# A change to a kernel

A Trainium2 kernel in Tile for eight cores. Each change is traced through the code before it is run; then its result is given, and at the end why.

## The inputs

From the reference program:

~~~python
kernel_name = 'mk_vit_tower_d1_tok_img512_r4_b00faf'
~~~

The reference program's inputs, by name, type and shape, before any split over the cores:

~~~text
x: bfloat16 [128, 2, 104, 104]
L0_tok_gamma: bfloat16 [10, 104, 104]
L0_tok_beta: bfloat16 [10, 104, 104]
L0_tok_W: bfloat16 [128, 10, 8, 8]
L0_tok_b: bfloat16 [128]
L0_attn_Wq: bfloat16 [128, 128]
L0_attn_bq: bfloat16 [128]
L0_attn_Wv: bfloat16 [128, 128]
L0_attn_bv: bfloat16 [128]
L0_attn_hyperplanes: bfloat16 [17, 5]
L0_ffn_ln1_g: bfloat16 [128]
L0_ffn_ln1_b: bfloat16 [128]
L0_ffn_Wq: bfloat16 [128, 128]
L0_ffn_bq: bfloat16 [128]
L0_ffn_Wk: bfloat16 [128, 128]
L0_ffn_bk: bfloat16 [128]
L0_ffn_Wv: bfloat16 [128, 128]
L0_ffn_bv: bfloat16 [128]
L0_ffn_Wo: bfloat16 [128, 128]
L0_ffn_bo: bfloat16 [128]
L0_ffn_gate_W: bfloat16 [128, 8]
L0_ffn_gate_b: bfloat16 [8]
L0_ffn_W1: bfloat16 [8, 128, 512]
L0_ffn_b1: bfloat16 [8, 512]
L0_ffn_W2: bfloat16 [8, 512, 128]
L0_ffn_b2: bfloat16 [8, 128]
~~~

## The kernel

This version passes the check below. Parts that the changes do not touch are left out, as marked.

~~~python
import math
import numpy as np
import concourse.bass as bass
import concourse.tile as tile
from concourse import mybir
A = mybir.ActivationFunctionType
ALU = mybir.AluOpType
AX = mybir.AxisListType
F32 = mybir.dt.float32
F16 = mybir.dt.float16
BF = mybir.dt.bfloat16
SQ128 = 1.0 / math.sqrt(128.0)
CNT = 10 * 104 * 104
GROUPS = ((0, 1), (2, 3), (4, 5), (6,), (7,))
NTS = {2: 18, 1: 14}
NT = 18
def input_shard_spec():
    return {"x": (("core_a", "core_b", "hbm"), None, None, None)}
def _consts():
    c16 = {}
    c16["ident"] = np.eye(128)
    ones = np.zeros((128, 128))
    ones[0] = 1
    c16["ones"] = ones
    m1 = np.eye(128)
    m1[127] = -1
    m1[:, 127] = 0
    c16["m1"] = m1
    c16["U"] = np.triu(np.ones((128, 128)), 1)
    c16["all1"] = np.ones((128, 128))
    c32, c32b = {}, {}
    p = np.arange(128)
    k4 = (p % 8) % 4
    wa, wc = (k4 == 0) * 1.0, (k4 == 3) * 1.0
    one = np.ones(128)
    c32["sw"] = np.stack([5 * one, -2 * one, -2 * wa, -2 * wc, wa, wc], 1)
    sel = np.zeros((128, 2, 104))
    for half in range(2):
        for b in range(8):
            for py in range(13):
                sel[(half * 8 + b) * 8:(half * 8 + b) * 8 + 8, half, py * 8 + b] = 1.0 / CNT
    c32["sel"] = sel.reshape(128, 208)
    bm = np.zeros((128, 8, 16))
    bm[p, p // 16] = 1
    c32b["bm"] = bm.reshape(128, 128)
    ev = ((p // 16) % 2 == 0) * 1.0
    c32b["par"] = np.stack([ev, 1 - ev], 1)
    c32b["tm"] = np.stack([(p >= 22) & (p < 63), (p >= 64) & (p < 106), p < 127], 1) * 1.0
    c32b["one"] = np.ones((128, 128))
    tv = c32b["tm"][:, 0] + c32b["tm"][:, 1]
    vm = np.stack([np.ones(128), tv, c32b["tm"][:, 2]] * 2, 1)
    c32b["vm"] = np.repeat(vm, 8, 1)
    c32b["neg"] = (vm - 1) * 8192.0
    c32b["slot"] = p[:, None] + 128.0 * np.arange(7)[None]
    c32b["tri"] = np.tile((64.0 * (np.arange(8)[None] < np.arange(8)[:, None])).reshape(1, 64), (128, 1))
    c32b["ktile"] = np.tile(np.repeat(64.0 * np.arange(NT), 8)[None], (128, 1))
    c32b["rev"] = np.tile(np.arange(8, 0, -1.0), (128, 6))
    return c16, c32, c32b
class K:
    pass
def kernel(tc, ins, outs):
    nc = tc.nc
    I = lambda n: ins["L0_" + n][tuple(slice(None) for _ in ins["L0_" + n].shape)]
    mm = nc.tensor.matmul
    V, S, P, T = nc.vector, nc.scalar, nc.gpsimd, nc.tensor
    import contextlib
    with contextlib.ExitStack() as es:
        cp = es.enter_context(tc.sbuf_pool(name="const", bufs=1))
        sp = es.enter_context(tc.sbuf_pool(name="work", bufs=2))
        ps = es.enter_context(tc.psum_pool(name="ps", bufs=2))
        def ps1(shape, dt, name):
            return ps.tile(shape, dt, name=name, tag="S", bufs=1)
        def psx(shape, dt, name):
            return ps.tile(shape, dt, name=name, tag="X", bufs=1)
        def pmm(shape, dt, name):
            return ps.tile(shape, dt, name=name, tag="mm", bufs=2)
        mh = cp.tile([128, 3], F32, name="mh")
        V.memset(mh[:], -0.5)
        def rpow(out, in_, eps, ex):
            P.tensor_scalar(out=out, in0=in_, scalar1=eps, scalar2=None, op0=ALU.add)
            P.tensor_tensor(out=out, in0=out, in1=ex, op=ALU.pow)
        c16, c32, c32b = _consts()
        def pack(d, np_dt, dt, nm):
            arr = np.concatenate([d[k] for k in d], 1).astype(np_dt)
            t = cp.tile([128, arr.shape[1]], dt, name=nm)
            nc.sync.dma_start(out=t[:], in_=nc.inline_tensor(np.ascontiguousarray(arr), name=nm + "_d")[:, :])
            o = 0
            r = {}
            for k in d:
                r[k] = (o, o + d[k].shape[1])
                o += d[k].shape[1]
            return lambda k, p0=0, p1=128: t[p0:p1, r[k][0]:r[k][1]]
        x = ins["x"]
        xg = sp.tile([128, 6032], BF, name="xg", tag="Pt", bufs=1)
        xs = xg[:, 0:2704]
        nc.sync.dma_start(out=xs, in_=x[:, :, :, :].rearrange("b c (k r) w -> (b c k) (r w)", r=26))
        xwt = sp.tile([128, 6912], BF, name="xwt", tag="stgC", bufs=1)
        xw = [xwt[0:104, 3328 * hf:3328 * hf + 3328].rearrange("p (c r w) -> p c r w", c=2, r=16) for hf in range(2)]
# ... lines 99 to 101 left out
        def load_x(hf):
            xv = x[8 * hf:8 * hf + 8, :, :, :]
            t = xwt[0:104, 3328 * hf:3328 * hf + 3328].rearrange("p (c r) -> p c r", c=2)
            for c in range(2):
                nc.sync.dma_start(out=t[8:96, c, :], in_=bass.AP(tensor=xv.tensor, offset=xv.offset + 10816 * c + 416, ap=[[832, 11], [21632, 8], [1, 1664]]))
            nc.sync.dma_start(out=xw[hf][0:8, :, 4:16, :], in_=xv[:, :, 0:12, :])
            nc.sync.dma_start(out=xw[hf][96:104, :, 0:12, :], in_=xv[:, :, 92:104, :])
        gbt = xg[0:65, 2704:6032].rearrange("p (a c r w) -> p a c r w", a=2, c=2, r=8)
        gb_raw = [gbt[:, 0], gbt[:, 1]]
        def load_gb(i, n):
            v = I(n)
            for c in range(2):
                nc.sync.dma_start(out=gb_raw[i][:, c].rearrange("p r w -> p (r w)"), in_=bass.AP(tensor=v.tensor, offset=v.offset + 10816 * c, ap=[[21632, 5], [832, 13], [1, 832]]))
        k16 = pack(c16, np.float16, F16, "k16")
        load_gb(0, "tok_gamma")
        load_x(0)
        k32a = pack(c32, np.float32, F32, "k32a")
        k32b = pack(c32b, np.float32, F32, "k32b")
        k32 = lambda k, *a: (k32a if k in c32 else k32b)(k, *a)
        cwr = cp.tile([128, 640], BF, name="cwr")
        nc.sync.dma_start(out=cwr[:], in_=I("tok_W").rearrange("e c r w -> e (c r w)"))
        load_gb(1, "tok_beta")
        W = {}
        for n in ("attn_Wq", "attn_Wv", "ffn_Wq", "ffn_Wk", "ffn_Wv", "ffn_Wo"):
            W[n] = cp.tile([128, 128], BF, name=n)
            nc.sync.dma_start(out=W[n][:], in_=I(n)[:, :])
        load_x(1)
        gw_w = cp.tile([128, 8], BF, name="gatew")
        nc.sync.dma_start(out=gw_w[:], in_=I("ffn_gate_W")[:, :])
        w1r = sp.tile([128, 8, 512], BF, name="w1r", tag="hid", bufs=1)
        wcat = cp.tile([128, 8, 1152], BF, name="wcat")
        RN = {}
        rows = cp.tile([1, 800], BF, name="rows")
        o = 0
        for n in ("tok_b", "attn_bv", "ffn_bo", "ffn_gate_b", "attn_bq", "ffn_bq", "ffn_bk"):
            ap = I(n)
            w = 8 if n == "ffn_gate_b" else 128
            RN[n] = (o, o + w)
            nc.sync.dma_start(out=rows[:, o:o + w], in_=ap.unsqueeze(0))
            o += w
        row = lambda n: rows[:, RN[n][0]:RN[n][1]]
        colb = cp.tile([128, 3], BF, name="colb")
        for i, n in enumerate(("ffn_ln1_g", "ffn_ln1_b", "ffn_bv")):
            nc.sync.dma_start(out=colb[:, i:i + 1], in_=I(n).unsqueeze(1))
        hyp = I("attn_hyperplanes")
        hy = cp.tile([128, 5], BF, name="hy")
        nc.sync.dma_start(out=hy[:], in_=bass.AP(tensor=hyp.tensor, offset=hyp.offset, ap=[[0, 8], [5, 16], [1, 5]]))
        hr = cp.tile([1, 5], BF, name="hr")
        nc.sync.dma_start(out=hr[:], in_=hyp[16:17, :])
        hbd = cp.tile([128, 8, 16], BF, name="hbd")
        V.memset(hbd[:], 0.0)
        V.tensor_tensor(out=hbd[:, :, 0:5], in0=k32("bm").rearrange("p (h y) -> p h y", h=8)[:, :, 0:5], in1=hy[:].unsqueeze(1).to_broadcast([128, 8, 5]), op=ALU.mult)
        hrow = cp.tile([1, 8, 16], BF, name="hrow")
        V.memset(hrow[:], 0.0)
        V.tensor_copy(hrow[:, :, 0:5], hr[:].unsqueeze(1).to_broadcast([1, 8, 5]))
        col = cp.tile([128, 3], F32, name="col")
        V.tensor_copy(col[:], colb[:])
        ident = k16("ident")
        identb = cp.tile([128, 128], BF, name="identb")
        V.tensor_copy(identb[:], ident)
        ones_row = k16("ones", 0, 1)
        sq = sp.tile([128, 2704], BF, name="sqs", tag="every", bufs=1)
        red = cp.tile([128, 2, 6], F32, name="red")
        xr = xs.rearrange("p (r w) -> p r w", w=104)
        qr = sq[:].rearrange("p (r w) -> p r w", w=104)
        def ecol(a):
            e = a[:, :, 0:4]
            return bass.AP(tensor=e.tensor, offset=e.offset, ap=[e.ap[0], e.ap[1], [100 * e.ap[2][0], 2], e.ap[2]])
        for n, f in enumerate((lambda a: a, ecol, lambda a: a[:, 0:4], lambda a: a[:, 22:26], lambda a: ecol(a[:, 0:4]), lambda a: ecol(a[:, 22:26]))):
            ii = f(xr)
            V.tensor_reduce(out=red[:, 0, n:n + 1], in_=ii, axis=AX.XYZ if len(ii.shape) == 4 else AX.XY, op=ALU.add)
            S.activation(f(qr), ii, A.Square, accum_out=red[:, 1, n:n + 1])
        wsum = cp.tile([128, 2], F32, name="wsum")
        V.tensor_tensor(out=red[:], in0=red[:], in1=k32("sw").unsqueeze(1).to_broadcast([128, 2, 6]), op=ALU.mult)
        V.tensor_reduce(out=wsum[:], in_=red[:], axis=AX.X, op=ALU.add)
        stp = pmm([104, 2, 2], F32, "stp")
        for hf in range(2):
            mm(stp[:, hf, :], lhsT=k32("sel")[:, 104 * hf:104 * hf + 104], rhs=wsum[:], start=True, stop=True)
        st = cp.tile([104, 2, 2], F32, name="st")
        V.tensor_copy(st[:], stp[:])
        imv = cp.tile([104, 3, 2], F32, name="imv")
        V.tensor_tensor(out=imv[:, 0, :], in0=st[:, :, 0], in1=st[:, :, 0], op=ALU.mult)
        V.tensor_tensor(out=imv[:, 0, :], in0=st[:, :, 1], in1=imv[:, 0, :], op=ALU.subtract)
        rpow(imv[:, 1, :], imv[:, 0, :], 1e-7, mh[0:104, 0:2])
        V.scalar_tensor_tensor(imv[:, 2, :], st[:, :, 0], -1.0, imv[:, 1, :], ALU.mult, ALU.mult)
        wt = cp.tile([128, 5, 128], BF, name="wt")
        pt = ps1([128, 5, 128], BF, "wtp")
        for s in range(5):
            T.transpose(pt[:, s, :], cwr[:, 128 * s:128 * s + 128], identb[:])
        S.copy(wt[:], pt[:])
        gT = cp.tile([128, 5, 13, 13], F16, name="gT")
        bT_ = cp.tile([128, 5, 170], BF, name="bT")
        V.memset(bT_[:, :, 169:170], 0.0)
        bT = bT_[:, :, 0:169].rearrange("k s (py px) -> k s py px", px=13)
        ar = sp.tile([128, 8832], F16, name="ar", tag="stgB", bufs=1)
# ... lines 197 to 204 left out
        gBt = sp.tile([128, 6912], F16, name="gBt", tag="stgA", bufs=1)
# ... lines 206 to 208 left out
        B1 = cp.tile([128, 3, 128], F32, name="B1")
# ... lines 210 to 217 left out
        bop = cp.tile([128, 128], F16, name="bop")
# ... lines 219 to 224 left out
        for n, bn in (("attn_Wq", "attn_bq"), ("ffn_Wq", "ffn_bq"), ("ffn_Wk", "ffn_bk")):
            t = cp.tile([128, 2, 2, 128], BF, name=n + "p")
            P.memset(t[:], 0.0)
            r = sp.tile([1, 2, 128], BF, name="rbp", tag="rbp")
# ... lines 229 to 237 left out
            bc = cp.tile([128, 2], F32, name=bn + "c")
# ... lines 239 to 243 left out
        thr = cp.tile([128, 1], F32, name="thr")
        V.tensor_scalar(out=thr[:], in0=pbb[:, 0:1], scalar1=-1.0, scalar2=None, op0=ALU.mult)
        bvt = cp.tile([128, 4, 128], F32, name="bvt")
# ... lines 247 to 250 left out
        nsq = cp.tile([128, 3, 8], F32, name="nsq")
        for i, (n, bn) in enumerate((("attn_Wq", "attn_bq"), ("ffn_Wq", "ffn_bq"), ("ffn_Wk", "ffn_bk"))):
            w2sq = sp.tile([128, 128], F32, name="w2sq", tag="w2sq")
            V.tensor_tensor(out=w2sq[:], in0=W[n][:], in1=W[n][:], op=ALU.mult)
            V.tensor_reduce(out=nsq[:, i], in_=w2sq[:].rearrange("p (h d) -> p h d", h=8), axis=AX.X, op=ALU.add)
            b2sq = sp.tile([1, 128], F32, name="b2sq", tag="b2sq")
            V.tensor_tensor(out=b2sq[:], in0=row(bn), in1=row(bn), op=ALU.mult)
            bs = sp.tile([1, 8], F32, name="bs", tag="bs")
# ... lines 259 to 262 left out
        nq = cp.tile([128, 3, 8], F32, name="nq")
        V.tensor_copy(nq[:], pn[:].rearrange("p (a h) -> p a h", a=3))
        V.tensor_tensor(out=nq[:, 1], in0=nq[:, 1], in1=nq[:, 2], op=ALU.add)
        nC = cp.tile([128, 2, 4], F32, name="nC")
# ... lines 267 to 270 left out
        for i in range(4):
            t = cp.tile([128, 4, 8, 17], F16, name=f"V{i}")
# ... lines 273 to 277 left out
        for i in range(4):
            t = cp.tile([128, 2, 3, 234], BF, name=f"E{i}")
# ... lines 280 to 283 left out
        hall = cp.tile([128, 8, 3, 128], F32, name="hall")
        yall = cp.tile([128, 8, 3, 128], BF, name="yall")
        Rall = cp.tile([128, 16, 24], F32, name="Rall")
        km7 = cp.tile([128, 1], F32, name="km7")
        V.memset(km7[:], -7.0)
        def tokenizer(hf):
            xn = ar[0:104, 0:3584].rearrange("p (c r w) -> p c r w", c=2, r=16)
            Y = ar[0:104, 3584:7168].rearrange("p (x u c r w) -> p x u c r w", x=14, u=2, c=2, r=8)
# ... lines 292 to 302 left out
            Pt = sp.tile([128, 5, 170, 8], F16, name="Pt", tag="Pt", bufs=1)
# ... lines 304 to 324 left out
        TL = lambda t, j: t[:, 106 * j:106 * j + 128]
        def lnstats(src):
            s6 = sp.tile([128, 3, 6], F32, name="s6", tag="s6")
            mv = sp.tile([128, 3, 2], F32, name="mv", tag="mv")
            for i in range(3):
                V.bn_stats(out=s6[:, i], in_=src[:, i])
            for i in range(3):
                V.bn_aggr(out=mv[:, i], in_=s6[:, i])
            rs = sp.tile([128, 3], F32, name="rs", tag="rs")
            rpow(rs[:], mv[:, :, 1], 1e-5, mh[:])
            return mv, rs
        def norm(eng, src, mv, rs, name):
            xn = sp.tile([128, 3, 128], F16, name=name, tag=name)
            for i in range(3):
                eng.tensor_scalar(out=xn[:, i], in0=src[:, i], scalar1=mv[:, i, 0:1], scalar2=rs[:, i:i + 1], op0=ALU.subtract, op1=ALU.mult)
            return xn
        def transp(xn, name, bufs=2, scale=None):
            pt = pmm([128, 340], F16, "ntp")
            for j in (1, 0, 2):
                T.transpose(TL(pt, j), xn[:, j], ident)
            xT = sp.tile([128, 340], F16, name=name, tag=name, bufs=bufs)
            if scale is None:
                V.tensor_copy(xT[:], pt[:])
            else:
                V.tensor_scalar(out=xT[:], in0=pt[:], scalar1=scale[0], scalar2=scale[1], op0=ALU.mult, op1=ALU.add)
            return xT
        def proj(n, bn, xT, name):
            pq = pmm([128, 2, 170], F32, "pq")
            for a in range(2):
                for b in range(2):
                    mm(pq[:, a], lhsT=Wp[n][:, a, b, :], rhs=xT[:, 170 * b:170 * b + 170], start=(b == 0), stop=(b == 1), skip_group_check=True)
            q = sp.tile([128, 2, 170], F16, name=name, tag=name)
            for a in range(2):
                S.activation(q[:, a], pq[:, a], A.Identity, bias=Bp[n][:, a:a + 1])
            return q
        def masked(q, name):
            t = sp.tile([128, 2, 384], F16, name=name, tag=name)
            for o0, c0, w, b in ((0, 0, 128, 0), (256, 42, 128, 1), (128, 106, 64, 0), (192, 0, 64, 1)):
                V.tensor_scalar(out=t[:, :, o0:o0 + w], in0=q[:, :, c0:c0 + w], scalar1=k32("par")[:, b:b + 1], scalar2=None, op0=ALU.mult)
            return t
# ... lines 365 to 378 left out
        def scores(*jobs):
            for s0, d0 in ((0, 0), (256, 169), (128, 338)):
                for dst, km, q, u in jobs:
                    for j in range(2):
                        g_ = 2 * (u % 2) + j
                        mm(dst[:, j, d0:d0 + 169], lhsT=km[32 * g_:32 * g_ + 32, u // 2, s0:s0 + 128], rhs=q[32 * g_:32 * g_ + 32, u // 2, 0:169], start=True, stop=True, skip_group_check=True, tile_position=(32 * g_, 0))
        def dotjob(r):
            st = prs[r // 4]
            d = psx([128, 2, 512], F32, "dot")
            return d, st.bm, st.bt, r % 4
        def same(d):
            smt = sp.tile([128, 2, 507], BF, name="sm", tag="sm")
            S.activation(smt[:], d[:, :, 0:507], A.Relu, bias=km7[:], scale=2.0)
            return smt
        def expo(sc, which, u, escale):
            E = Et[ecount[0] % 4]
            ecount[0] += 1
            S.activation(E[:, :, :, 0:169], sc[:, :, 0:507].rearrange("p j (s t) -> p j s t", s=3), A.Exp, bias=nC[:, which, u:u + 1], scale=escale)
            return E
        def av(po, E, u, v):
            for j in range(2):
                h = 2 * u + j
                f = E[:, j].rearrange("p s t -> p (s t)")
                for o, terms in ((0, ((0, 0), (468, 2))), (2, ((234 + 42, 1), (468 + 42, 3))), (1, ((106, 0), (234 - 64, 1), (468 + 106, 2), (468 - 64, 3)))):
                    for n, (c0, vs) in enumerate(terms):
                        mm(po[:, o, h, :], lhsT=f[:, c0:c0 + 128], rhs=v[:, vs, h, :], start=(n == 0), stop=(n == len(terms) - 1), skip_group_check=True)
        def divide(po, slot, dt, name):
            R = Rall[:, slot].rearrange("p (a h) -> p a h", a=3)
            V.reciprocal(R, po[:, :, :, 16])
            O = sp.tile([128, 3, 8, 16], dt, name=name, tag=name)
            V.tensor_tensor(out=O[:], in0=po[:, :, :, 0:16], in1=R.unsqueeze(3).to_broadcast([128, 3, 8, 16]), op=ALU.mult)
            return O[:].rearrange("p a h d -> p a (h d)")
        def ppo():
            return ps.tile([128, 3, 8, 17], F32, name="po", tag="po", bufs=2)
        class Pair:
            pass
        prs = [Pair() for _ in range(8)]
        def prep1(p):
            st = prs[p]
            h = hall[:, p]
            mv, rs = lnstats(h)
            yield
            xn = norm(P, h, mv, rs, "xn1")
            yield
            xT = transp(xn, "x1T")
            yield
            st.q = proj("attn_Wq", "attn_bq", xT, "q1")
            st.v1 = Vt[p % 2]
            vproj("attn_Wv", xT, True, st.v1)
            yield
            pbt = pmm([128, 340], F32, "pbt")
            mm(pbt[:], lhsT=hbd[:].rearrange("p h y -> p (h y)"), rhs=st.q[:].rearrange("p a t -> p (a t)"), start=True, stop=True)
            st.km = masked(st.q, "k1m")
            st.bt = sp.tile([128, 2, 170], F16, name="bt", tag="bt")
            V.tensor_scalar(out=st.bt[:].rearrange("p a t -> p (a t)"), in0=pbt[:], scalar1=thr[:], scalar2=0.5, op0=ALU.is_ge, op1=ALU.subtract)
            yield
            st.bm = masked(st.bt, "btm")
            yield
        def prep2(p):
            st = prs[p]
            h = hall[:, p]
            O = divide(st.po1, 2 * p, F32, "O1")
            yield
# ... lines 442 to 445 left out
            yield
            st.xT2 = transp(xn, "x2T", bufs=3)
            yield
            st.k2 = proj("ffn_Wk", "ffn_bk", st.xT2, "k2")
# ... lines 450 to 452 left out
            st.v2 = Vt[2 + p % 2]
            vproj("ffn_Wv", st.xT2, False, st.v2)
            yield
        def post2(p):
            st = prs[p]
            O = divide(st.po2, 2 * p + 1, F16, "O2")
            yield
            pt = pmm([128, 3, 128], F16, "otp")
            for i in range(3):
                T.transpose(pt[:, i], O[:, i], ident)
            OT = sp.tile([128, 3, 128], F16, name="OT", tag="OT")
            S.copy(OT[:], pt[:])
            yield
            pr2 = pmm([128, 3, 128], F32, "pr2")
            for j in range(3):
                mm(pr2[:, j], lhsT=TL(st.xT2, j), rhs=ident, start=True, stop=False, skip_group_check=True)
                mm(pr2[:, j], lhsT=ones_m, rhs=bop[:], start=False, stop=False, skip_group_check=True)
                mm(pr2[:, j], lhsT=OT[:, j], rhs=W["ffn_Wo"][:], start=False, stop=True, skip_group_check=True)
            mv, rs = lnstats(pr2)
            yield
            g_ = next(g for g in GROUPS if p in g)
            lead, off = prs[g_[0]], 3 * g_.index(p)
            if p == g_[0]:
                lead.Zg = sp.tile([128, 6, 128], F16, name="Zg", tag="Zg")
                lead.lg = sp.tile([128, 6, 8], F32, name="lg", tag="lg")
            z = lead.Zg[:, off:off + 3]
            for i in range(3):
                V.tensor_scalar(out=z[:, i], in0=pr2[:, i], scalar1=mv[:, i, 0:1], scalar2=rs[:, i:i + 1], op0=ALU.subtract, op1=ALU.mult)
            yield
            zT = transp(z, "zT")
            P.memset(z[:, :, 127:128], 1.0)
            pg = pmm([128, 3, 8], F32, "pg")
            for j in range(3):
                for k in range(2):
                    mm(pg[:, j], lhsT=TL(zT, j), rhs=gate_hl[:, k], start=(k == 0), stop=(k == 1), skip_group_check=True)
            V.tensor_tensor(out=lead.lg[:, off:off + 3], in0=pg[:], in1=gbB[:].unsqueeze(1).to_broadcast([128, 3, 8]), op=ALU.add)
            st.done = True
            yield
        ggw = cp.tile([128, 8], F32, name="ggw")
        V.tensor_scalar(out=ggw[:], in0=gw_w[:], scalar1=col[:, 0:1], scalar2=None, op0=ALU.mult)
        gate_hl = cp.tile([128, 2, 8], F16, name="gate_hl")
        V.tensor_copy(gate_hl[:, 0], ggw[:])
        V.tensor_tensor(out=gate_hl[:, 1], in0=ggw[:], in1=gate_hl[:, 0], op=ALU.subtract)
        pgb = pmm([128, 8], F32, "pgb")
        bcolB = cp.tile([128, 128], BF, name="bcolB")
        V.tensor_copy(bcolB[:], colb[:, 1:2].to_broadcast([128, 128]))
        mm(pgb[:], lhsT=bcolB[:], rhs=gw_w[:], start=True, stop=False)
        mm(pgb[:], lhsT=ones_row, rhs=row("ffn_gate_b"), start=False, stop=True)
        gbB = cp.tile([128, 8], F32, name="gbB")
        V.tensor_copy(gbB[:], pgb[:])
        AT = cp.tile([128, 128], BF, name="AT")
        V.tensor_scalar(out=AT[:], in0=k16("m1"), scalar1=col[:, 0:1], scalar2=None, op0=ALU.mult)
        V.tensor_copy(AT[:, 127:128], colb[:, 1:2])
        iota = cp.tile([128, 64 * NT], F16, name="iota")
        P.iota(iota[:], pattern=[[1, 64 * NT]], base=0, channel_multiplier=0, allow_small_or_imprecise_dtypes=True)
        e127 = cp.tile([1, 128], BF, name="e127")
        V.memset(e127[:], 0.0)
        V.memset(e127[:, 127:128], 1.0)
        b1r = sp.tile([1, 8, 512], BF, name="b1r", tag="every", bufs=1)
        def fold():
            P.memset(wcat[:, :, 1024:1152], 0.0)
            nc.gpsimd.dma_start(out=b1r[:], in_=I("ffn_b1").unsqueeze(0))
            nc.gpsimd.dma_start(out=w1r[:], in_=I("ffn_W1").rearrange("e d f -> d e f"))
            nc.gpsimd.dma_start(out=wcat[0:1, :, 1024:1152], in_=I("ffn_b2").unsqueeze(0))
            yield
            for e in range(8):
                nc.gpsimd.dma_start(out=wcat[:, e, 512:1024].rearrange("p (c d) -> p c d", c=4), in_=I("ffn_W2")[e].rearrange("(c p) d -> p c d", p=128))
            for e in range(8):
                pf = pmm([128, 512], F32, "pf")
                mm(pf[:], lhsT=AT[:], rhs=w1r[:, e], start=True, stop=False)
                mm(pf[:], lhsT=e127[:], rhs=b1r[:, e], start=False, stop=True)
                o = wcat[:, e, 0:512].bitcast(F16)
                if e % 2:
                    S.copy(o, pf[:])
                else:
                    V.tensor_copy(o, pf[:])
                yield
        def moe(gi):
            pairs = GROUPS[gi]
            nt = 3 * len(pairs)
            NT = NTS[len(pairs)]
            last = gi == len(GROUPS) - 1
            st = prs[pairs[0]]
            while not getattr(prs[pairs[-1]], "done", False):
                yield
            lg, Zg = st.lg[:, 0:nt], st.Zg
            sm = lambda n, *w: sp.tile([128, *w], F32, name=n, tag=n)
            c3 = lambda k, w: k32(k)[:, 0:nt * w]
            mx, gw, oh = sm("gmx", 6, 1)[:, 0:nt], sm("gw", 6)[:, 0:nt], sm("oh", 6, 8)[:, 0:nt]
            sx, ex = sm("gsx", 6, 1)[:, 0:nt], sm("ex", 6, 8)[:, 0:nt]
            f2 = lambda t: t.rearrange("p a b -> p (a b)")
            V.tensor_reduce(out=mx, in_=lg, axis=AX.X, op=ALU.max)
            V.tensor_tensor(out=lg, in0=lg, in1=mx.to_broadcast([128, nt, 8]), op=ALU.subtract)
            V.scalar_tensor_tensor(f2(oh), f2(lg), 0.0, c3("rev", 8), ALU.is_ge, ALU.mult)
            V.tensor_reduce(out=mx, in_=oh, axis=AX.X, op=ALU.max)
            V.tensor_tensor(out=oh, in0=oh, in1=mx.to_broadcast([128, nt, 8]), op=ALU.is_equal)
            oh16 = sp.tile([128, 6, 8], F16, name="oh16", tag="oh16")[:, 0:nt]
            V.tensor_tensor(out=f2(oh16), in0=f2(oh), in1=c3("vm", 8), op=ALU.mult)
            S.activation(ex, lg, A.Exp)
            pp = pmm([128, 7, 8], F32, "pp")
            mm(pp[:, 6], lhsT=k16("all1"), rhs=oh16[:, 0], start=True, stop=False, skip_group_check=True)
            for i in range(1, nt):
                mm(pp[:, 6], lhsT=k16("all1"), rhs=oh16[:, i], start=False, stop=(i == nt - 1), skip_group_check=True)
            mm(pp[:, 0:nt].rearrange("p a b -> p (a b)"), lhsT=k16("U"), rhs=f2(oh16), start=True, stop=False, skip_group_check=True)
            for i in range(nt - 1):
                mm(pp[:, i + 1:nt], lhsT=k16("all1"), rhs=oh16[:, i].unsqueeze(1).to_broadcast([128, nt - 1 - i, 8]), start=False, stop=(i == nt - 2), skip_group_check=True)
            tl, t8, bs, cum = sm("tl", 8), sm("t8", 8, 8), sm("base", 8), sm("cum", 8)
            V.tensor_scalar(out=tl[:], in0=pp[:, 6], scalar1=1.0 / 64, scalar2=0.4921875, op0=ALU.mult, op1=ALU.add)
            V.tensor_scalar(out=tl[:], in0=tl[:], scalar1=8388608.0, scalar2=8388608.0, op0=ALU.add, op1=ALU.subtract)
            V.tensor_tensor(out=t8[:], in0=tl[:].unsqueeze(1).to_broadcast([128, 8, 8]), in1=k32("tri").rearrange("p (a b) -> p a b", a=8), op=ALU.mult)
            V.tensor_reduce(out=bs[:], in_=t8[:], axis=AX.X, op=ALU.add)
            V.scalar_tensor_tensor(cum[:], tl[:], 64.0, bs[:], ALU.mult, ALU.add)
            eid = sp.tile([1, NT, 8], F32, name="eid", tag="eid")
            eidf, eidi = sp.tile([1, NT], F32, name="eidf", tag="eidf"), sp.tile([1, NT], mybir.dt.int32, name="eidi", tag="eidi")
            V.tensor_tensor(out=eid[:], in0=k32("ktile", 0, 1)[:, 0:8 * NT].rearrange("p (a b) -> p a b", a=NT), in1=cum[0:1].unsqueeze(1).to_broadcast([1, NT, 8]), op=ALU.is_ge)
            V.tensor_reduce(out=eidf[:], in_=eid[:], axis=AX.X, op=ALU.add)
            V.tensor_scalar(out=eidi[:], in0=eidf[:], scalar1=7.0, scalar2=None, op0=ALU.min)
            stg = []
            for c in range(3):
                stg.append(sp.tile([128, 6, 1152], BF, name=f"stg{c}", tag=("stgA", "stgB", "stgC")[c], bufs=1))
            for c in range(0, NT, 6):
                n = min(6, NT - c)
                _, evs = nc.values_load_multi_w_load_instructions(eidi[0:1, c:c + n], engines=[mybir.EngineType.SP], min_val=0, max_val=7, skip_runtime_bounds_check_because="computed as min(count, 7) of non-negative counts")
                for k in range(c, c + n):
                    nc.sync.dma_start(out=stg[k // 6][:, k % 6:k % 6 + 1, :], in_=wcat[:, bass.ds(evs[k - c], 1), :])
            while late:
                late.pop(0)()
            yield
            pos, posi = sm("pos", 6)[:, 0:nt], sp.tile([128, 6], mybir.dt.int32, name="posi", tag="posi")[:, 0:nt]
            pr_ = sm("prk", 6, 8)[:, 0:nt]
            V.tensor_tensor(out=pr_, in0=pp[:, 0:nt], in1=bs[:].unsqueeze(1).to_broadcast([128, nt, 8]), op=ALU.add)
            V.tensor_tensor(out=pr_, in0=pr_, in1=oh16, op=ALU.mult)
            V.tensor_reduce(out=pos, in_=pr_, axis=AX.X, op=ALU.add)
            if last:
                pB = pmm([128, 384], F32, "pB")
                for i in range(nt):
                    dg = sp.tile([128, 128], F16, name="dg", tag="dg")
                    V.tensor_scalar(out=dg[:], in0=ident, scalar1=pos[:, i:i + 1], scalar2=None, op0=ALU.mult)
                    mm(pB[:, 128 * i:128 * i + 128], lhsT=k16("all1"), rhs=dg[:], start=True, stop=True, skip_group_check=True)
            else:
                V.tensor_copy(posi, pos)
            posn = sm("posn", 6)[:, 0:nt]
            V.tensor_tensor(out=posn, in0=pos, in1=c3("neg", 1), op=ALU.add)
            yield
            Pmt = sp.tile([128, 6912], F16, name="Pm", tag="Pt", bufs=1)
            Pm = Pmt[:, 0:nt * 64 * NT].rearrange("p (i s) -> p i s", i=nt)
            for i in range(nt):
                V.tensor_scalar(out=Pm[:, i], in0=iota[:, 0:64 * NT], scalar1=posn[:, i:i + 1], scalar2=None, op0=ALU.is_equal)
                if i == 2 and nt == 6:
                    yield
            V.tensor_reduce(out=sx, in_=ex, axis=AX.X, op=ALU.add)
            V.reciprocal(gw, sx.rearrange("p a b -> p (a b)"))
            yield
            us = sp.tile([128, 1152], F16, name="us", tag="us", bufs=1)
            w = 384 if NT == 18 else 448
            for c in range(64 * NT // w):
                pu = pmm([128, 512], F32, "pu")
                for i in range(nt):
                    mm(pu[:, 0:w], lhsT=Zg[:, i], rhs=Pm[:, i, w * c:w * c + w], start=(i == 0), stop=(i == nt - 1))
                S.copy(us[:, w * c:w * c + w], pu[:, 0:w])
                yield
            if last:
                posB = Pmt[:, 2688:3072]
                S.copy(posB, pB[:])
                PT = Pmt[:, 3072:5760].rearrange("p (k s) -> p k s", k=7)
                for k in range(7):
                    V.tensor_scalar(out=PT[:, k], in0=posB, scalar1=k32("slot")[:, k:k + 1], scalar2=None, op0=ALU.is_equal)
            else:
                for _ in range(4):
                    yield
            ys = sp.tile([128, 9, 128], F16, name="ys", tag="ys", bufs=1)
            hid = sp.tile([128, 9, 2, 4, 64], F16, name="hid", tag="hid", bufs=1)
            ms = tc.manual_schedule(engines={mybir.EngineType.Activation})
            ms.__enter__()
            hpb = tc.high_priority(offset=800)
            hpb.__enter__()
            for k in range(0, NT, 2):
                ph = pmm([128, 2, 4, 64], F32, "ph")
                for t in range(2):
                    for c in range(4):
                        mm(ph[:, t, c], lhsT=stg[(k + t) // 6][:, (k + t) % 6, 128 * c:128 * c + 128].bitcast(F16), rhs=us[:, 64 * (k + t):64 * (k + t) + 64], start=True, stop=True, skip_group_check=True)
                S.activation(hid[:, k // 2], ph[:], A.Gelu_apprx_tanh)
            hpb.__exit__(None, None, None)
            ms.__exit__(None, None, None)
            yield
            for k in range(0, NT, 2):
                if k % 8 == 0:
                    py_ = pmm([128, 4, 128], F32, "py")
                for c in range(5):
                    for t in range(2):
                        w = stg[(k + t) // 6][:, (k + t) % 6, 512 + 128 * c:640 + 128 * c]
                        l = hid[:, k // 2, t, c, :] if c < 4 else k16("ones")[:, 0:64]
                        mm(py_[64 * t:64 * t + 64, (k // 2) % 4, :], lhsT=l, rhs=w, start=(c == 0), stop=(c == 4), skip_group_check=True)
                if k % 8 == 6 or k == NT - 2:
                    k0 = k // 8 * 4
                    V.tensor_copy(ys[:, k0:k // 2 + 1], py_[:, 0:k // 2 + 1 - k0])
                    if not last:
                        yield
            if last:
                yt = pmm([128, 3, 128], F32, "yt2")
                for i in range(nt):
                    for k in range(7):
                        mm(yt[:, i], lhsT=PT[:, k, 128 * i:128 * i + 128], rhs=ys[:, k], start=(k == 0), stop=(k == 6), skip_group_check=True)
            else:
                nc.sync.dma_start(out=ydr[gi][:, :].rearrange("(k p) d -> p k d", p=128), in_=ys[:, 0:NT // 2])
                yt = sp.tile([128, 6, 128], F16, name="yt", tag="yt", bufs=1)
                for i in range(nt):
                    P.indirect_dma_start(yt[:, i], None, ydr[gi][:, :], bass.IndirectOffsetOnAxis(ap=posi[:, i:i + 1], axis=0))
            yield
            for i in range(nt):
                p = pairs[i // 3]
                V.scalar_tensor_tensor(yall[:, p, i % 3], yt[:, i], gw[:, i:i + 1], hall[:, p, i % 3], ALU.mult, ALU.add)
            gather(pairs)
        ydr = [nc.dram_tensor(f"ydr{i}", [64 * NTS[len(g)], 128], F16) for i, g in enumerate(GROUPS)]
        ov = outs[0][:, :, :].rearrange("(r q b) t e -> r q (b t) e", r=8, b=2)
        late = []
        tail = Pair()
        def gather(pairs):
            if len(pairs) == 2 or not hasattr(tail, "t"):
                every = sp.tile([128, 8, 2, 3, 128], BF, name="every", tag="every", bufs=1)
            if len(pairs) == 1:
                if not hasattr(tail, "t"):
                    tail.t, tail.n = every, 0
                dst = tail.t[:, :, tail.n:tail.n + 1]
                tail.n += 1
            else:
                dst = every[:]
            n = len(pairs)
            with tc.collective(replica_groups=[list(range(8))], shared_outs=[dst], sems=1) as cc:
                (recv,) = cc.sems
                cc.remote_dma_broadcast_einops(dst.rearrange("p r q j e -> p r (q j e)"), yall[:, pairs[0]:pairs[0] + n].rearrange("p a i e -> p (a i e)"), remote_sem=recv, repeat="R p f -> S p R f")
                cc.wait_inc(recv, 16, acquire=[dst])
            def store():
                for q, p in enumerate(pairs):
                    for j, p0, p1, t0 in ((0, 0, 128, 0), (1, 22, 63, 128), (1, 64, 106, 169), (2, 0, 127, 211)):
                        nc.sync.dma_start(out=ov[:, p, t0:t0 + p1 - p0, :].rearrange("r p e -> p r e"), in_=dst[p0:p1, :, q, j, :])
            late.append(store)
        LAG = 8
        active = []
        front = []
        def add(it):
            active.append(it)
            return it
        def step(n=1):
            for _ in range(n):
                for it in list(active):
                    with tc.high_priority(offset=150) if it in front else contextlib.nullcontext():
                        try:
                            next(it)
                        except StopIteration:
                            active.remove(it)
        def run(it):
            with tc.high_priority(offset=150):
                for _ in it:
                    pass
            if it in active:
                active.remove(it)
# ... lines 710 to 713 left out
        def flush():
            for which, p, u, E in pend:
                st = prs[p]
                if u == 0:
                    setattr(st, which, ppo())
                av(getattr(st, which), E, u, st.v1 if which == "po1" else st.v2)
            pend.clear()
        d0 = dotjob(0)
        scores(d0)
        sm_next = same(d0[0])
        for r in range(4 * 8 + LAG):
            p1, u1 = divmod(r, 4)
            p2, u2 = divmod(r - LAG, 4)
            if r == 0:
                gens["t"] = add(tokenizer(1))
            if u1 == 0 and p1 + 1 < 8:
                if p1 + 1 == 4:
                    run(gens["t"])
                gens[1, p1 + 1] = add(prep1(p1 + 1))
                front.append(gens[1, p1 + 1])
            if p1 < 8 and u1 == 0 and p1 > 0:
                run(gens[1, p1])
            if 0 <= p2 < 8 and u2 == 0:
                run(gens[2, p2])
            new = []
            hp = tc.high_priority(offset=250)
            hp.__enter__()
            if p1 < 8:
                st = prs[p1]
                sc = ps1([128, 2, 512], F32, "sc1")
                jobs = [(sc, st.km, st.q, u1)]
                if r + 1 < 32:
# ... lines 746 to 748 left out
                scores(*jobs)
                V.scalar_tensor_tensor(sc[:, :, 0:507], sm_next[:], 30.0, sc[:, :, 0:507], ALU.add, ALU.mult)
                if r + 1 < 32:
                    sm_next = same(jobs[1][0])
            if 0 <= p2 < 8:
                st2 = prs[p2]
                sc2 = psx([128, 2, 512], F32, "sc2")
                scores((sc2, st2.km2, st2.q2, u2))
                new.append(("po2", p2, u2, expo(sc2, 1, u2, 0.25)))
            if p1 < 8:
                new.append(("po1", p1, u1, expo(sc, 0, u1, SQ128)))
            hp.__exit__(None, None, None)
            flush()
            if u1 == 0 and 1 <= p1 <= 8:
                gens[2, p1 - 1] = add(prep2(p1 - 1))
                front.append(gens[2, p1 - 1])
            if u2 == 0 and 1 <= p2:
                gens[3, p2 - 1] = add(post2(p2 - 1))
                for gi, g in enumerate(GROUPS):
                    if g[-1] == p2 - 1:
                        add(moe(gi))
            step(2)
            if r == 6:
                add(fold())
            pend.extend(new)
        flush()
        gens[3, 7] = add(post2(7))
        add(moe(len(GROUPS) - 1))
        while active:
            step(1)
        while late:
            late.pop(0)()
~~~

## The check

Each version is built for the chip and then run in the instruction-level simulator with its race detector on. The run must end, and the outputs must be finite and agree with the reference within bounds. A version can fail by a data race, a semaphore race, a deadlock, NaN or inf, wrong values, a read of memory that it has not written, or a refusal by the build. The simulator fills memory that was never written with NaN and refuses most reads of bytes that still belong to an earlier tile. Tile gives a tile its slot at its first write; tiles of one tag take their slots in the order in which the code first writes them, while other ready work may be reordered; a deadlock over slots is found when the kernel is built. The race detector takes semaphore waits and drains, with what follows from them, as order. Queue order serves between TensorE's matmuls and transposes, except in the row-tile case below; on another engine it does not order a compute instruction's write after an earlier compute instruction's read, whatever the distance. It also counts as data races, when nothing orders them, two engines on one PSUM bank and 32-partition quadrant, reads included; two matmuls from different row tiles of one tiling mode into one bank and quadrant; and two Pool instructions in which different Q7 cores both read or both write the same 16 partitions, the cores being counted from each operand's start partition. A wait on an engine's compute instruction covers its earlier compute instructions. Most reads of SBUF or PSUM bytes last written under another tensor's name are refused, padding included.

## Change 1, to the kernel above

~~~diff
--- before.py
+++ after.py
@@ -12,7 +12,7 @@
 SQ128 = 1.0 / math.sqrt(128.0)
 CNT = 10 * 104 * 104
 GROUPS = ((0, 1), (2, 3), (4, 5), (6,), (7,))
-NTS = {2: 18, 1: 14}
+SORTED = 3
 NT = 18
 def input_shard_spec():
     return {"x": (("core_a", "core_b", "hbm"), None, None, None)}
@@ -51,7 +51,6 @@
     vm = np.stack([np.ones(128), tv, c32b["tm"][:, 2]] * 2, 1)
     c32b["vm"] = np.repeat(vm, 8, 1)
     c32b["neg"] = (vm - 1) * 8192.0
-    c32b["slot"] = p[:, None] + 128.0 * np.arange(7)[None]
     c32b["tri"] = np.tile((64.0 * (np.arange(8)[None] < np.arange(8)[:, None])).reshape(1, 64), (128, 1))
     c32b["ktile"] = np.tile(np.repeat(64.0 * np.arange(NT), 8)[None], (128, 1))
     c32b["rev"] = np.tile(np.arange(8, 0, -1.0), (128, 6))
@@ -529,11 +528,9 @@
                 yield
         def moe(gi):
             pairs = GROUPS[gi]
-            nt = 3 * len(pairs)
-            NT = NTS[len(pairs)]
-            last = gi == len(GROUPS) - 1
+            nt = 6
             st = prs[pairs[0]]
-            while not getattr(prs[pairs[-1]], "done", False):
+            while not getattr(prs[pairs[-1]], "done", False) or gi not in turn:
                 yield
             lg, Zg = st.lg[:, 0:nt], st.Zg
             sm = lambda n, *w: sp.tile([128, *w], F32, name=n, tag=n)
@@ -583,14 +580,7 @@
             V.tensor_tensor(out=pr_, in0=pp[:, 0:nt], in1=bs[:].unsqueeze(1).to_broadcast([128, nt, 8]), op=ALU.add)
             V.tensor_tensor(out=pr_, in0=pr_, in1=oh16, op=ALU.mult)
             V.tensor_reduce(out=pos, in_=pr_, axis=AX.X, op=ALU.add)
-            if last:
-                pB = pmm([128, 384], F32, "pB")
-                for i in range(nt):
-                    dg = sp.tile([128, 128], F16, name="dg", tag="dg")
-                    V.tensor_scalar(out=dg[:], in0=ident, scalar1=pos[:, i:i + 1], scalar2=None, op0=ALU.mult)
-                    mm(pB[:, 128 * i:128 * i + 128], lhsT=k16("all1"), rhs=dg[:], start=True, stop=True, skip_group_check=True)
-            else:
-                V.tensor_copy(posi, pos)
+            V.tensor_scalar(out=posi, in0=pos, scalar1=64.0 * NT - 1, scalar2=None, op0=ALU.min)
             posn = sm("posn", 6)[:, 0:nt]
             V.tensor_tensor(out=posn, in0=pos, in1=c3("neg", 1), op=ALU.add)
             yield
@@ -598,28 +588,21 @@
             Pm = Pmt[:, 0:nt * 64 * NT].rearrange("p (i s) -> p i s", i=nt)
             for i in range(nt):
                 V.tensor_scalar(out=Pm[:, i], in0=iota[:, 0:64 * NT], scalar1=posn[:, i:i + 1], scalar2=None, op0=ALU.is_equal)
-                if i == 2 and nt == 6:
+                if i == 2:
                     yield
             V.tensor_reduce(out=sx, in_=ex, axis=AX.X, op=ALU.add)
             V.reciprocal(gw, sx.rearrange("p a b -> p (a b)"))
             yield
             us = sp.tile([128, 1152], F16, name="us", tag="us", bufs=1)
-            w = 384 if NT == 18 else 448
+            w = 384
             for c in range(64 * NT // w):
                 pu = pmm([128, 512], F32, "pu")
                 for i in range(nt):
                     mm(pu[:, 0:w], lhsT=Zg[:, i], rhs=Pm[:, i, w * c:w * c + w], start=(i == 0), stop=(i == nt - 1))
                 S.copy(us[:, w * c:w * c + w], pu[:, 0:w])
                 yield
-            if last:
-                posB = Pmt[:, 2688:3072]
-                S.copy(posB, pB[:])
-                PT = Pmt[:, 3072:5760].rearrange("p (k s) -> p k s", k=7)
-                for k in range(7):
-                    V.tensor_scalar(out=PT[:, k], in0=posB, scalar1=k32("slot")[:, k:k + 1], scalar2=None, op0=ALU.is_equal)
-            else:
-                for _ in range(4):
-                    yield
+            for _ in range(4):
+                yield
             ys = sp.tile([128, 9, 128], F16, name="ys", tag="ys", bufs=1)
             hid = sp.tile([128, 9, 2, 4, 64], F16, name="hid", tag="hid", bufs=1)
             ms = tc.manual_schedule(engines={mybir.EngineType.Activation})
@@ -646,24 +629,62 @@
                 if k % 8 == 6 or k == NT - 2:
                     k0 = k // 8 * 4
                     V.tensor_copy(ys[:, k0:k // 2 + 1], py_[:, 0:k // 2 + 1 - k0])
-                    if not last:
-                        yield
-            if last:
-                yt = pmm([128, 3, 128], F32, "yt2")
-                for i in range(nt):
-                    for k in range(7):
-                        mm(yt[:, i], lhsT=PT[:, k, 128 * i:128 * i + 128], rhs=ys[:, k], start=(k == 0), stop=(k == 6), skip_group_check=True)
-            else:
-                nc.sync.dma_start(out=ydr[gi][:, :].rearrange("(k p) d -> p k d", p=128), in_=ys[:, 0:NT // 2])
-                yt = sp.tile([128, 6, 128], F16, name="yt", tag="yt", bufs=1)
-                for i in range(nt):
-                    P.indirect_dma_start(yt[:, i], None, ydr[gi][:, :], bass.IndirectOffsetOnAxis(ap=posi[:, i:i + 1], axis=0))
+                    if k == NT - 2:
+                        turn.add(gi + 1)
+                    yield
+            nc.sync.dma_start(out=ydr[gi][:, :].rearrange("(k p) d -> p k d", p=128), in_=ys[:, 0:NT // 2])
+            yt = sp.tile([128, 6, 128], F16, name="yt", tag="yt", bufs=1)
+            for i in range(nt):
+                P.indirect_dma_start(yt[:, i], None, ydr[gi][:, :], bass.IndirectOffsetOnAxis(ap=posi[:, i:i + 1], axis=0))
             yield
             for i in range(nt):
                 p = pairs[i // 3]
                 V.scalar_tensor_tensor(yall[:, p, i % 3], yt[:, i], gw[:, i:i + 1], hall[:, p, i % 3], ALU.mult, ALU.add)
             gather(pairs)
-        ydr = [nc.dram_tensor(f"ydr{i}", [64 * NTS[len(g)], 128], F16) for i, g in enumerate(GROUPS)]
+        turn = {0}
+        def dense(gi):
+            (p,) = GROUPS[gi]
+            st = prs[p]
+            while not getattr(st, "done", False) or gi not in turn:
+                yield
+            lg, z = st.lg[:, 0:3], st.Zg[:, 0:3]
+            zT = transp(z, "x1T")
+            hid = sp.tile([128, 2, 4, 340], F16, name="hidd", tag="hid", bufs=1)
+            def w1(e):
+                for c in range(0, 4, 2):
+                    ph = (psx if c == 2 and gi == len(GROUPS) - 1 else ps1)([128, 2, 512], F32, "phd")
+                    for k in range(2):
+                        mm(ph[:, k, 0:340], lhsT=wcat[:, e, 128 * (c + k):128 * (c + k) + 128].bitcast(F16), rhs=zT[:, 0:340], start=True, stop=True, skip_group_check=True)
+                    S.activation(hid[:, e % 2, c:c + 2, 0:340], ph[:, :, 0:340], A.Gelu_apprx_tanh)
+            sm = lambda n, *w: sp.tile([128, *w], F32, name=n, tag=n)
+            mx, gw, oh = sm("gmx", 6, 1)[:, 0:3], sm("gw", 6)[:, 0:3], sm("oh", 6, 8)[:, 0:3]
+            sx, ex = sm("gsx", 6, 1)[:, 0:3], sm("ex", 6, 8)[:, 0:3]
+            f2 = lambda t: t.rearrange("p a b -> p (a b)")
+            V.tensor_reduce(out=mx, in_=lg, axis=AX.X, op=ALU.max)
+            V.tensor_tensor(out=lg, in0=lg, in1=mx.to_broadcast([128, 3, 8]), op=ALU.subtract)
+            S.activation(ex, lg, A.Exp)
+            w1(0)
+            V.scalar_tensor_tensor(f2(oh), f2(lg), 0.0, k32("rev")[:, 0:24], ALU.is_ge, ALU.mult)
+            V.tensor_reduce(out=mx, in_=oh, axis=AX.X, op=ALU.max)
+            V.tensor_tensor(out=oh, in0=oh, in1=mx.to_broadcast([128, 3, 8]), op=ALU.is_equal)
+            V.tensor_reduce(out=sx, in_=ex, axis=AX.X, op=ALU.add)
+            V.reciprocal(gw, f2(sx))
+            V.tensor_tensor(out=oh, in0=oh, in1=gw.unsqueeze(2).to_broadcast([128, 3, 8]), op=ALU.mult)
+            yield
+            for e in range(8):
+                if e < 7:
+                    w1(e + 1)
+                pw = pmm([128, 3, 128], F32, "pw")
+                for i in range(3):
+                    for c in range(5):
+                        l = TL(hid[:, e % 2, c], i) if c < 4 else k16("ones")[:, 0:128]
+                        mm(pw[:, i], lhsT=l, rhs=wcat[:, e, 512 + 128 * c:640 + 128 * c], start=(c == 0), stop=(c == 4), skip_group_check=True)
+                for i in range(3):
+                    V.scalar_tensor_tensor(yall[:, p, i] if e == 7 else hall[:, p, i], pw[:, i], oh[:, i, e:e + 1], hall[:, p, i], ALU.mult, ALU.add)
+                yield
+            turn.add(gi + 1)
+            gather((p,))
+        ydr = [nc.dram_tensor(f"ydr{i}", [64 * NT, 128], F16) for i in range(SORTED)]
         ov = outs[0][:, :, :].rearrange("(r q b) t e -> r q (b t) e", r=8, b=2)
         late = []
         tail = Pair()
@@ -766,14 +787,14 @@
                 gens[3, p2 - 1] = add(post2(p2 - 1))
                 for gi, g in enumerate(GROUPS):
                     if g[-1] == p2 - 1:
-                        add(moe(gi))
+                        add((moe if gi < SORTED else dense)(gi))
             step(2)
             if r == 6:
                 add(fold())
             pend.extend(new)
         flush()
         gens[3, 7] = add(post2(7))
-        add(moe(len(GROUPS) - 1))
+        add(dense(len(GROUPS) - 1))
         while active:
             step(1)
         while late:
~~~

### Trace

1. Hunks in order.
   - `NTS` becomes `SORTED = 3`; module `NT = 18` stays.
   - The `slot` constant goes.
   - `moe` gets `nt = 6`, the global `NT` and a `turn` gate.
   - The last-group `pB`/`dg` code is replaced by a clamped `posi`.
   - `w = 384`, and the `PT` code goes.
   - `turn.add(gi + 1)` follows the last `py` copy; the `yt2` branch goes.
   - New `dense` serves groups 3 and 4. It uses tags `x1T`, `hid`, `mm`, `S`, `X`, `gmx`, `gw`, `oh`, `gsx`, `ex`, and writes `hall` and `yall`.
   - `ydr` has three buffers of 1152 rows.
   - The dispatch picks `moe` or `dense`.

2. Is a removed name still read? In `moe`, `last` had four uses, all replaced. With no local assignment left, `NT` resolves to the module's 18. `"slot"` was read only in the `PT` loop, and `pack` computes its offsets from the dict. `ydr[gi]` is indexed only by gi 0..2. In the printed lines nothing dangles.

3. Clamp: `posi` is int32 written by a VectorE `tensor_scalar`, the form `eidi` already has. A two-pair group has 2*(128+83+127) = 676 valid tokens. Eight experts need at most 18 tiles of 64, so positions stay below 1152 and 1151 changes no valid value.

4. Gate: can `turn` starve? It starts as {0}. For k=16 = NT-2 the copy branch is entered and the next index is added. `dense(3)` adds 4 at its end. Each group waits only on an earlier one, and `while active: step(1)` keeps stepping. No generator is left waiting.

5. Step numbers, counting from 1 at r=16, two per r.
   - `post2(1)` sets `done` in step 5, so `moe(0)` starts there. Its yields are 1, 2, 3 (i==2), 4, 5–7 (chunks), 8–11, 12, 13, 14, 15 (turn), 16. Thus turn is in step 19 and gather in step 21.
   - `moe(1)` is added at r=24 and its pair is done in step 21. `moe(0)` stands earlier in `active`, so its `late.append` precedes the pop in `moe(1)`.
   - `moe(2)` likewise starts in step 37, adds turn 3 in 51 and gathers in 53.
   - `dense(3)` starts in 51, runs e=0..7 in 52..59 and gathers in 60. `dense(4)` starts in 60.

6. Tag `every`, bufs=1. `dense` has no `while late`, so store 2, appended in step 53, is traced only at the very end. Yet `gather((6,))` in step 60 allocates a new `every`, since `tail.t` does not exist. Does this deadlock? The new tile's first write needs the slot of group 2's tile, whose release depends on all its accessors, including store 2's DMAs traced later. Those DMAs depend only on group 2's collective and its `wait_inc`, not on anything of `gather((6,))`, and allocate no tile. Tile schedules when the context closes and may let ready work overtake a blocked first write. The stores can issue on SP, free the slot, and let the gather follow. The dependency graph has no cycle. `gather((7,))` uses `tail.t` and allocates nothing that it writes. Some risk remains if the collective held back later-traced work, but no printed line says it does.

7. Tag `hid`, bufs=1: `moe(2)`'s last `hid` reads are the k=16 matmuls, traced before `turn.add(3)`; `dense(3)`'s reads all precede `turn.add(4)`. The dense tile is 2*4*340*2 = 5440 bytes against 9216 for `moe`, so the slot does not grow.

8. PSUM: `phd` is [128,2,512] F32, two banks, as `sc1` and `dot` are. S, X, mm and po take 2 banks each, 8 in all. `sc1` ends at r=31, before `dense(3)` first uses S. X is taken only by `dense(4)`, after the last `sc2`. Each `ph[:, k, 0:340]` takes 1360 bytes of its own bank. In `pw` the three groups share a bank but run one after another. The Trainium skill's PSUM page says `first_mm` clears bits, not data, so finished columns keep their sums.

9. `zT`: does it hold the constant feature? `post2` does `P.memset(z[:, :, 127:128], 1.0)` after its own transpose and before `done`, so the dense transpose sees row 127 = 1. This matches `AT`, whose column 127 is the ln bias and whose `m1` folds feature 127 away. All 340 columns are written: 0..127, 106..233, 212..339. Of tile 1's overlaps, only invalid rows 0..21 and 106..127 are replaced. `x1T` has two slots, and prep1 has ended by r=28.

10. Products: W1 chunk c as lhsT [feature, hidden] with `zT` gives [hidden, 340]. `TL(hid[:, e % 2, c], i)` reads columns 106i..106i+127, so row p of tile i meets `hall[:, p, i]` for valid rows. W2 takes columns 512+128c. For c=4, `ones` row 0 times `wcat[:, e, 1024:1152]` adds b2, whose other rows `fold` zeroes. Matmul operand widths are legal: 340 moving, 128 stationary columns.

11. Double buffer by hand: w1(0) fills half 0. At e=0 w1(1) fills half 1 and half 0 is read. At e=1 w1(2) rewrites half 0, which Tile orders after those reads. At e=7 there is no w1 and half 1 is read. Nothing stale is consumed.

12. Gating: `rev` gives the first maximum, so `oh` is one-hot and is then scaled by 1/sum(exp). Accumulating into `hall` adds exactly one expert's gated output plus the residual. For e=7, `yall` receives it. No printed line reads pair 6's or 7's `hall` afterwards; part of prep2 is left out, but that generator ended earlier. Without `vm`, invalid rows take finite values and `store` skips them. `pw` is the only PSUM tensor input, which the PSUM page requires of a VectorE instruction; `hall` is SBUF F32.

13. Slots across groups: `Zg` and `lg` have two buffers. Pair 7's `Zg` is first written in step 52, needing group 2's, last read in step 43. `gw` and `oh` of `dense(3)` need `moe(1)`'s, finished in step 37. For `mm`, pair 7's `pr2` lives from 51 to 52 with only one `pw` between, so two buffers suffice.

14. Weighing: values, shapes and ordinary slots agree. The riskiest access is the new `every` of `gather((6,))` against the late store 2. What closes it is that `late.append(store)`'s DMAs read only an already received tile and can go ahead of the blocked gather. The forecast is a pass, with a slot deadlock as the main alternative.

Verdict before the run: it passes the check (chance of passing: 79 in 100).

### Result

The version passed the check.

## Why change 1 passed

A near version read memory that it had not written, or went out of bounds:

~~~text
concourse.bass_interp.WorkerFailure: Worker process crashed during simulation: 1 (exit code 1), 3 (exit code 1), 4 (exit code 1), 5 (exit code 1), 6 (exit code 1), 7 (exit code 1), 8 (exit code 1)
Worker 1 raised RuntimeError: Attempt to read data for sbuf tensor hidd_4996 (id: 392) accessed memory that's potentially conflicting with
- hid_4775 (line 607, id: 388)
(The other workers' errors are in this exception's `raised`, and on stderr.)
~~~

From that version to this one:

~~~diff
--- before.py
+++ after.py
@@ -655,6 +655,6 @@
                     ph = (psx if c == 2 and gi == len(GROUPS) - 1 else ps1)([128, 2, 512], F32, "phd")
                     for k in range(2):
-                        mm(ph[:, k, 0:338], lhsT=wcat[:, e, 128 * (c + k):128 * (c + k) + 128].bitcast(F16), rhs=zT[:, 0:338], start=True, stop=True, skip_group_check=True)
-                    S.activation(hid[:, e % 2, c:c + 2, 0:338], ph[:, :, 0:338], A.Gelu_apprx_tanh)
+                        mm(ph[:, k, 0:340], lhsT=wcat[:, e, 128 * (c + k):128 * (c + k) + 128].bitcast(F16), rhs=zT[:, 0:340], start=True, stop=True, skip_group_check=True)
+                    S.activation(hid[:, e % 2, c:c + 2, 0:340], ph[:, :, 0:340], A.Gelu_apprx_tanh)
             sm = lambda n, *w: sp.tile([128, *w], F32, name=n, tag=n)
             mx, gw, oh = sm("gmx", 6, 1)[:, 0:3], sm("gw", 6)[:, 0:3], sm("oh", 6, 8)[:, 0:3]
~~~

`dense` keeps its hidden activations in `hidd`, tag `hid`, bufs=1, the slot that `moe`'s `hid` used before. The first product writes columns 0 to 339 of each chunk through `S.activation(hid[:, e % 2, c:c + 2, 0:340], ...)`. The second reads `TL(hid[:, e % 2, c], i)`, which is columns 106i to 106i+127: 0–127, 106–233 and 212–339. Written and read ranges agree, and `zT` has all 340 columns because the three transposes cover the same ranges.

The near version wrote only `0:338`. Its i=2 weight read still took columns 338 and 339, which no instruction had written under `hidd`. Those bytes belonged to the earlier tile of the tag, and the message says so: a read of `hidd_4996` is "potentially conflicting with" `hid_4775`, likely `moe(2)`'s tile.

Column 338 is not padding. It is row 126 of tile 2, which `store` writes out (`(2, 0, 127, 211)`): with the padding column 169 at the end of the first half of 170, the last of the 338 tokens falls on column 338. Of the two, only 339 is padding. The deciding rule is the check's refusal of reads of bytes last written under another tensor's name, as the message shows. What the near version would give on a chip was not run.

The trace in hindsight. The forecast was right. Steps 9 and 10 came nearest to the deciding point: all 340 columns of `zT` are written, and the weight reads run from 106i to 106i+127. Neither step sets the `0:340` write of `hidd` beside the read that ends at column 339, and step 7 gives only the order of the reads in the `hid` slot and the sizes, 5440 and 9216 bytes. The recounted step numbers, banks and bytes hold. The result settles step 6's open doubt: the `every` slot with its late store makes no deadlock in this build. The left-out part of prep2 was named in step 12 and carried no finding.

To carry over. When a new tile takes over a shared tag's slot, compare the columns its producer writes with the furthest column that any shifted window reads, here 212 + 128 = 340 columns rather than the 338 tokens, since a padding column inside the layout moves the last token to column 338 and the window reads one column more.
